# A change to a kernel

A Trainium2 kernel in raw Bass. Each change is traced through the code before it is run; then its result is given, and at the end why.

## The inputs

From the reference program:

~~~python
kernel_name = 'mk_gnn_resnorm_d1_gnn_r8_d4ac92'
_drawn_inputs = setup_inputs
def setup_inputs(seed: int=0):
    np.random.seed(seed)
    _w = jnp.asarray
    def _rec_inputs():
        import jax
        import jax.numpy as jnp
        _gk = jax.random.key(seed)
        x = -6.415e-05 + 1 * jax.random.normal(jax.random.fold_in(_gk, 1), (6250, 512), jnp.float32)
        _s = jax.random.randint(jax.random.fold_in(_gk, 2), (50000,), 0, 6250, jnp.int32)
        _d = jax.random.randint(jax.random.fold_in(_gk, 3), (50000,), 0, 6250, jnp.int32)
        _loop = jnp.arange(6250, dtype=jnp.int32)
        src = jnp.concatenate([_s, _d, _loop])
        dst = jnp.concatenate([_d, _s, _loop])
        _o = jnp.argsort(dst, stable=True)
        src = src[_o]
        dst = dst[_o]
        edge_type_8 = jax.random.randint(jax.random.fold_in(_gk, 12), (106250,), 0, 8, jnp.int32)
        return (x, src, dst, edge_type_8)
    x, src, dst, edge_type_8 = _rec_inputs()
    def _L0_gnn_setup():
        import jax, jax.numpy as jnp
        import numpy as np
        N_NODES = 2500
        N_EDGES = 40000
        N_REL = 8
        D_IN = 512
        D_OUT = 512
        key = jax.random.key(seed)
        k1, k2, k3, k4, k5 = jax.random.split(key, 5)
        x = jax.random.normal(k1, (N_NODES, D_IN), dtype=jnp.float32)
        W_self = jax.random.normal(k2, (D_OUT, D_IN), dtype=jnp.float32) * 0.05
        W_rel = jax.random.normal(k3, (N_REL, D_OUT, D_IN), dtype=jnp.float32) * 0.05
        bias = jnp.zeros((D_OUT,), dtype=jnp.float32)
        edge_index = jax.random.randint(k4, (2, N_EDGES), 0, N_NODES, dtype=jnp.int64)
        edge_type = jax.random.randint(k5, (N_EDGES,), 0, N_REL, dtype=jnp.int64)
        return {'x': x, 'W_self': W_self, 'W_rel': W_rel, 'bias': bias, 'edge_index': edge_index, 'edge_type': edge_type}
    _L0_gnn_all = _L0_gnn_setup()
    _L0_gnn_in = {k: v for k, v in _L0_gnn_all.items() if k in ('W_self', 'W_rel', 'bias')}
    del _L0_gnn_all
    return {'x': x, 'src': src, 'dst': dst, 'edge_type_8': edge_type_8, 'L0_gnn_W_self': _L0_gnn_in['W_self'], 'L0_gnn_W_rel': _L0_gnn_in['W_rel'], 'L0_gnn_bias': _L0_gnn_in['bias']}
def setup_inputs(seed=0):
    import zlib
    import numpy as np
    out = dict(_drawn_inputs(seed))
    spreads = {'L0_gnn_bias': (0.0, 0.1)}
    factors = {}
    for name, (base, spread) in spreads.items():
        noise = np.random.default_rng([zlib.crc32(name.encode()), seed]).standard_normal(out[name].shape)
        drawn = base * np.exp(spread * noise) if base else spread * noise
        out[name] = jnp.asarray(drawn.astype(out[name].dtype))
    for name, factor in factors.items():
        out[name] = (out[name] * factor).astype(out[name].dtype)
    return out
~~~

## The kernel

This version passes the check below. Parts that the changes do not touch are left out, as marked.

~~~python
import concourse.bass as bass
from concourse import mybir
from contextlib import ExitStack
def build_gnn(nc, x, src, dst, etype, w_self, w_rel, bias, out):
    f32, f16, i32 = mybir.dt.float32, mybir.dt.float16, mybir.dt.int32
    ALU, ACT, AX = mybir.AluOpType, mybir.ActivationFunctionType, mybir.AxisListType
    ds = bass.ds
    P = 128
    N, D = x.shape
    R = w_rel.shape[0]
    E = src.shape[0]
    KB = D // P
    NT = -(-N // P)
    LAST = N - (NT - 1) * P
    PAIRS = (NT - 1) // 2
    C = -(-E // P)
    C = -(-C // NT) * NT
    SC = C // NT
    E_LAST = E - (P - 1) * C
    CPT = -(-((E + NT * (P - 1)) // P) // NT)
    HALF = CPT // 2
    CG = -(-(CPT * NT) // P)
    NCP = CG * P
    GC = 16
    INVALID = float(P << 16)
    EPS = 1e-5
    SX, SW, SH, SWT = 2.0 ** 6, 2.0 ** 10, 2.0 ** 6, 2.0 ** 10
    ACC_ACT = NT * 2 // 5
    BANKS = 6
    HIST_END = 3
    KPT = 9
    K = HIST_END * 2 * KPT
    COUNT = 6
    SCAN = COUNT + NCP // GC // 8
    LOOK = SCAN + R // 2
    assert E_LAST > 0 and 2 * PAIRS + 1 == NT and CPT % BANKS == 0 and CPT % 2 == 0
    assert K > NT and LOOK + NCP // GC // 8 <= PAIRS and NCP % (8 * GC) == 0
    h = nc.dram_tensor("h_parts", [N * R, 2 * D], f16, kind="Internal").ap()
    h_rows = h.rearrange("(n r) d -> n (r d)", r=R)
    records = nc.dram_tensor("records", [C * P + P, 1], f32, kind="Internal").ap()
    rowids = nc.dram_tensor("sorted_rows", [NCP * P], f16, kind="Internal").ap()
    ctx = ExitStack()
    with ctx:
        def sb(name, shape, dt):
            return ctx.enter_context(nc.sbuf_tensor(name, shape, dt))
        def sem(name):
            return ctx.enter_context(nc.semaphore(name))
        wrel = sb("wrel", [P, R, KB, 2, D], f16)
        wself = sb("wself", [P, KB, 2, D], f16)
        xst = sb("xst", [P, 2, D], f32)
        xT = sb("xT", [P, 2, 2, KB * P], f16)
        arena = sb("arena", [P, NT * D], f32)
        gidx = sb("gidx", [P, NCP], i32)
        rowT = sb("rowT", [P, NCP], f16)
        wgt = sb("wgt", [P, NCP, 2], f32)
        onehot = sb("onehot", [P, BANKS, 2, P], f16)
        tile_i = sb("tile_i", [1, NCP], i32)
        ident = sb("ident", [P, P], f32)
        before = sb("before", [P, P], f32)
        ones = sb("ones", [P, P], f32)
        diag = sb("diag", [P, CG, P], f32)
        iota_row = sb("iota_row", [P, P], f16)
        iota_part = sb("iota_part", [P, 1], f32)
        iota_k = sb("iota_k", [P, K], f32)
        chunk_of = sb("chunk_of", [P, CG], f32)
        idx_a = sb("idx_a", [P, max(SC, CPT)], i32)
        rec_a = sb("rec_a", [P, SC], f32)
# ... lines 68 to 84 left out
        acc = arena[:, :].rearrange("p (t d) -> p t d", d=D)
        used = [0]
        def view(n, dt, at=None):
            size = {f32: 4, i32: 4, f16: 2}[dt] * n
            start = used[0] if at is None else at
            used[0] = start + size
            assert start % 4 == 0 and size % 4 == 0 and used[0] <= NT * D * 4, (start, size)
            v = arena[:, start // 4:(start + size) // 4]
            return v if dt == f32 else v.bitcast(dt)
        hst = view(2 * R * 2 * D, f16).rearrange("p (j r c d) -> p j r c d", j=2, r=R, c=2)
        counts_at = used[0]
        cnt = view(R * NCP, f32).rearrange("p (r c) -> p r c", r=R)
        inv = view(R * 2 * NCP, f16, at=counts_at).rearrange("p (r q c) -> p r q c", r=R, q=2)
        rel1 = view(NCP * R, f16).rearrange("p (c r) -> p c r", r=R)
        dbuf_at = used[0]
        D1 = view(2 * GC * P, f16).rearrange("p (j c d) -> p j c d", j=2, c=GC)
        rows_b = view(2 * GC * P, f16).rearrange("p (j c d) -> p j c d", j=2, c=GC)
        same_prev = view(NCP, f16)
        same_next = view(NCP, f16)
        run = view(NCP, f32)
        prod = view(GC * 2 * R, f32).rearrange("p (c r q) -> p c r q", q=2, r=R)
        wst = view(2 * KB * D, f32, at=0).rearrange("p (j b i) -> p j b i", j=2, b=KB)
        even = -(-(C + 1) // 2) * 2
        key = view(even, f16, at=counts_at)[:, 0:C + 1]
        onek = view(even, f16)[:, 0:C]
        cum = view(even, f16)[:, 0:C]
        onesc = view(even, f16)[:, 0:C]
# ... lines 112 to 117 left out
        tmp_i = view(C + 1, i32)
        pos_i = view(C, i32)
        assert used[0] <= dbuf_at
        slotc = view(NCP, f32, at=dbuf_at)
        slotc_i = view(NCP, i32)
        rowc = view(NCP, f16)
        rec_i = view(NCP, i32)
        relT = view(NCP, f32)
        tmpc = view(NCP, f32, at=dbuf_at)
        cmp = view(2 * CG * NT, f32, at=dbuf_at).rearrange("p (a g k) -> p a g k", a=2, g=CG)
        gath = wrel[:, 0:5].rearrange("p r k a d -> p (r k a d)")[:, 0:CPT * 2 * D].rearrange(
            "p (b q d) -> p b q d", b=CPT, q=2)
        dgrp = wrel[:, 5].rearrange("p k a d -> p (k a d)")[:, 0:2 * HALF * P].rearrange(
            "p (j c d) -> p j c d", j=2, c=HALF)
        stat = wrel[:, 6].rearrange("p k a d -> p (k a d)").bitcast(f32)
        stats = stat[:, 0:6 * NT].rearrange("p (t s) -> p t s", s=6)
        mean, var, rstd, nbias = (stat[:, (6 + n) * NT:(7 + n) * NT] for n in range(4))
        psT = [ctx.enter_context(nc.psum_tensor(f"psT{j}", [P, D], f32)) for j in range(2)]
        psH = [ctx.enter_context(nc.psum_tensor(f"psH{j}", [P, D], f32)) for j in range(4)]
        psM = [ctx.enter_context(nc.psum_tensor(f"psM{j}", [P, D], f32)) for j in range(2)]
        ps2 = psH + psM
        s_const = sem("consts_made")
# ... lines 140 to 144 left out
        s_w = [sem(f"w_loaded{j}") for j in range(2)]
# ... lines 146 to 148 left out
        s_dve = sem("dve_step")
# ... lines 150 to 165 left out
        s_stage = sem("scatter_staged")
        s_sc = [sem(f"scattered{j}") for j in range(SC)]
        s_slotg = sem("slots_gathered")
        s_rowc = sem("slots_masked")
        s_slotT = sem("slots_transposed")
        s_rowst = sem("rowids_stored")
        s_D1 = sem("row_one_hots_made")
        s_cnt = sem("group_counted")
        s_cntc = sem("counts_copied")
        s_inv = sem("inverses_made")
        s_rb = [sem(f"rows_broadcast{j}") for j in range(2)]
        s_DT = sem("transposed_one_hots_made")
        s_look = sem("group_looked_up")
        s_w8 = sem("weights_made")
        s_go = sem("pool_waits_passed")
        s_accz = sem("acc_initialised")
        s_idx = sem("indices_staged")
        s_g = [sem(f"gathered{b}") for b in range(CPT)]
        s_D = sem("edge_one_hots_made")
        s_S = sem("edge_weights_placed")
        s_mm = sem("chunk_summed")
        s_acc = sem("chunk_added")
        s_x2 = sem("x_reloaded")
        s_x2T = sem("x2_transposed")
        s_x2hi = sem("x2_high_made")
        s_x2lo = sem("x2_low_made")
        s_self = sem("self_summed")
        s_own = sem("self_landed")
        s_selfa = sem("self_added")
        s_mv = sem("moments_made")
        s_std = sem("deviation_made")
        s_rstd = sem("scales_made")
        s_y = [sem(f"normalised{j}") for j in range(2)]
        s_out = sem("out_stored")
        block = ctx.enter_context(nc.Block())
        def flat(t):
            return t.rearrange("p a b -> p (a b)")
        @block.sync
        def _(sp):
            sp.dma_start(wst[:, 0], w_rel[0].rearrange("(b p) i -> p b i", p=P)).then_inc(s_w[0], 16)
            sp.dma_start(wst[:, 1], w_rel[1].rearrange("(b p) i -> p b i", p=P)).then_inc(s_w[1], 16)
            sp.dma_start(xst[:, 0], x[0:P, :]).then_inc(s_x[0], 16)
            sp.dma_start(xst[:, 1], x[P:2 * P, :]).then_inc(s_x[1], 16)
            with sp.Fori(1, R // 2) as u:
                for j in range(2):
                    sp.wait_ge(s_wT, KB * (2 * u + j - 1))
                    sp.dma_start(wst[:, j], w_rel[ds(2 * u + j, 1)].rearrange("r (b p) i -> p (r b) i", p=P)).then_inc(s_w[j], 16)
            sp.wait_ge(s_wT, KB * (R - 1))
            sp.dma_start(wst[:, 0], w_self.rearrange("(b p) i -> p b i", p=P)).then_inc(s_w[0], 16)
            sp.wait_ge(s_blank, 1)
            sp.dma_start(dst_i[0:P - 1, :], bass.AP(tensor=dst.tensor, offset=dst.offset, ap=[[C, P - 1], [1, C + 1]])).then_inc(s_edges, 16)
            sp.dma_start(dst_i[P - 1:P, 0:E_LAST], dst[(P - 1) * C:E].rearrange("(p c) -> p c", p=1)).then_inc(s_edges, 16)
            for arr, buf in ((src, src_i), (etype, et_i)):
                sp.dma_start(buf[0:P - 1, :], arr[0:(P - 1) * C].rearrange("(p c) -> p c", c=C)).then_inc(s_edges, 16)
                sp.dma_start(buf[P - 1:P, 0:E_LAST], arr[(P - 1) * C:E].rearrange("(p c) -> p c", p=1)).then_inc(s_edges, 16)
            sp.dma_start(biasb[:], bias.rearrange("(o d) -> o d", o=1).broadcast_to([P, D])).then_inc(s_bias, 16)
            def store_h(t, j, n=P):
                sp.wait_ge(s_hlo, 4 + R * (t + 1))
                sp.dma_start(h_rows[ds(t * P, n), :],
                             hst[0:n, j].rearrange("p r c d -> p (r c d)")).then_inc(s_st[j], 16)
            with sp.Fori(0, PAIRS - 1) as u:
                for j in range(2):
                    t = 2 * u + j
                    sp.wait_ge(s_xT, t + 1)
                    sp.dma_start(xst[:, j], x[ds((t + 2) * P, P), :]).then_inc(s_x[j], 16)
                    store_h(t, j)
            sp.wait_ge(s_xT, NT - 2)
            sp.dma_start(xst[0:LAST, 0], x[(NT - 1) * P:N, :]).then_inc(s_x[0], 16)
            store_h(NT - 3, 0)
            store_h(NT - 2, 1)
            store_h(NT - 1, 0, LAST)
            with sp.Fori(0, NT - 1) as i:
                sp.wait_ge(s_selfa, i + 1)
                sp.dma_start(xst[:, 0], x[ds(i * P, P), :]).then_inc(s_x2, 16)
            sp.wait_ge(s_selfa, NT)
            sp.dma_start(xst[0:LAST, 0], x[(NT - 1) * P:N, :]).then_inc(s_x2, 16)
            with sp.Fori(0, PAIRS) as i:
                for j in range(2):
                    sp.wait_ge(s_y[j], i + 1)
                    sp.dma_start(out[ds((2 * i + j) * P, P), :], flat(acc[:, ds(2 * i + j, 1), :])).then_inc(s_out, 16)
            sp.wait_ge(s_y[0], PAIRS + 1)
            sp.dma_start(out[(NT - 1) * P:N, :], acc[0:LAST, NT - 1, :]).then_inc(s_out, 16)
            sp.wait_ge(s_out, 16 * NT)
        @block.tensor
        def _(pe):
            pe.wait_ge(s_const, 6)
            def w_transposes(j, n_w, g):
                pe.wait_ge(s_w[j], 16 * n_w)
                for k in range(KB):
                    pe.wait_ge(s_wlo, g + k + 1)
                    for b in range(KB):
                        last = nc.tensor.transpose(psH[k][:, b * P:(b + 1) * P], wst[:, j, b, k * P:(k + 1) * P], ident[:])
                    last.then_inc(s_wT, 1)
            with pe.Fori(0, R // 2) as u:
                for j in range(2):
                    w_transposes(j, u + 1, (2 * u + j) * KB)
            w_transposes(0, R // 2 + 1, R * KB)
            def x_transposes(j, n_x, t):
                pe.wait_ge(s_x[j], 16 * n_x)
                pe.wait_ge(s_xlo, t + 1)
                for k in range(KB):
                    last = nc.tensor.transpose(psT[j][:, k * P:(k + 1) * P], xst[:, j, k * P:(k + 1) * P], ident[:])
                last.then_inc(s_xT, 1)
            def products(bank, j, w):
                for k in range(KB):
                    hi, lo = xT[:, j, 0, k * P:(k + 1) * P], xT[:, j, 1, k * P:(k + 1) * P]
                    nc.tensor.matmul(bank[:], hi, w[:, k, 0, :], start=(k == 0), stop=False)
                    nc.tensor.matmul(bank[:], hi, w[:, k, 1, :], start=False, stop=False)
                    last = nc.tensor.matmul(bank[:], lo, w[:, k, 0, :], start=False, stop=(k == KB - 1))
                return last
            def tile_products(j, t, group=None, g0=0):
                pe.wait_ge(s_xlo, 2 + t + 1)
                for r in range(R):
                    pe.wait_ge(s_hlo, R * t + r + 1)
                    products(psH[r % 4], j, wrel[:, r]).then_inc(s_h, 1)
                    if group and r % 2:
                        group(g0 + r // 2, r // 2 % 2)
            def pair(u, mid=None, group=None, g0=0):
                x_transposes(1, u + 1, 2 * u + 1)
                tile_products(0, 2 * u, group, g0)
                x_transposes(0, u + 2, 2 * u + 2)
                if mid:
                    mid()
                tile_products(1, 2 * u + 1, group, g0 + 4)
            def totals():
                pe.wait_ge(s_hist, 1)
                nc.tensor.matmul(psM[0][:, 0:K], ones[:], hist[:], start=True, stop=True)
                nc.tensor.matmul(psM[0][:, K:K + 1], ones[:], unsorted[:], start=True, stop=True)
                nc.tensor.matmul(psM[1][:, 0:K], before[:], hist[:], start=True, stop=True).then_inc(s_tot, 1)
            def chunk_tiles():
                pe.wait_ge(s_tab, 1)
                for g in range(CG):
                    last = nc.tensor.matmul(psM[g // 4][:, (g % 4) * P:(g % 4 + 1) * P], ones[:], diag[:, g, :],
                                            start=True, stop=True)
                last.then_inc(s_tiles, 1)
            def slot_transposes():
                pe.wait_ge(s_rowc, 1)
                for g in range(CG):
                    last = nc.tensor.transpose(psM[g // 4][:, (g % 4) * P:(g % 4 + 1) * P], slotc[:, g * P:(g + 1) * P], ident[:])
                last.then_inc(s_slotT, 1)
            def count(g, j):
                pe.wait_ge(s_D1, g + 1)
                pe.wait_ge(s_cntc, g + 1)
                for c in range(GC):
                    last = nc.tensor.matmul(psM[j][:, c * R:(c + 1) * R], D1[:, j, c, :],
                                            flat(rel1[:, ds(g * GC + c, 1), :]), start=True, stop=True)
                last.then_inc(s_cnt, 1)
            def look_up(g, j):
                pe.wait_ge(s_DT, 2 + g + 1)
                pe.wait_ge(s_w8, g + 1)
                for c in range(GC):
                    last = nc.tensor.matmul(psM[j][:, c * 2 * R:(c + 1) * 2 * R], D1[:, j, c, :],
                                            inv[:, :, :, ds(g * GC + c, 1)].rearrange("p r q c -> p (r q c)"),
                                            start=True, stop=True)
                last.then_inc(s_look, 1)
            pe.wait_ge(s_wlo, KB + KB * (R + 1))
            x_transposes(0, 1, 0)
            with pe.Fori(0, HIST_END) as u:
                pair(u)
            pair(HIST_END, mid=totals)
# ... lines 326 to 336 left out
            with pe.Fori(0, NT) as i:
                for s in range(CPT):
                    c = CPT * i + s
                    if s == 5:
                        pe.wait_ge(s_x2, 16 * (i + 1))
                        pe.wait_ge(s_x2lo, i + 1)
                        for k in range(KB):
                            last = nc.tensor.transpose(psT[0][:, k * P:(k + 1) * P], xst[:, 0, k * P:(k + 1) * P], ident[:])
                        last.then_inc(s_x2T, 1)
                    b = s % BANKS
                    pe.wait_ge(s_S, HALF + c + 1)
                    pe.wait_ge(s_acc, c + 1)
                    pe.wait_ge(s_g[s], 16 * (i + 1))
# ... lines 350 to 358 left out
        def _(act):
            act.sem_inc(s_cntc, 2)
            def w_high(dest, g, k):
                act.wait_ge(s_wT, g + k + 1)
                nc.scalar.activation(dest, psH[k][:], ACT.Copy, scale=SW).then_inc(s_whi, 1)
# ... lines 364 to 368 left out
            def x_high(j, t, reused=True):
                act.wait_ge(s_xT, t + 1)
                if reused:
                    act.wait_ge(s_h, R * (t - 1))
                nc.scalar.activation(xT[:, j, 0, :], psT[j][:], ACT.Copy, scale=SX).then_inc(s_xhi, 1)
            def h_high(j, t, reused=True, group=None, g0=0):
                for r in range(R):
                    act.wait_ge(s_h, R * t + r + 1)
                    if r == 0 and reused:
                        act.wait_ge(s_st[j], 8 * (t - j))
                    nc.scalar.activation(hst[:, j, r, 0, :], psH[r % 4][:], ACT.Copy,
                                         scale=SH / (SX * SW)).then_inc(s_hhi, 1)
                    if group and r % 2:
                        group(g0 + r // 2, r // 2 % 2)
            def copy_counts(g, j):
                act.wait_ge(s_cnt, 2 + g + 1)
                nc.scalar.activation(cnt[:, :, ds(g * GC, GC)],
                                     psM[j][:, 0:GC * R].rearrange("p (c r) -> p r c", r=R), ACT.Copy).then_inc(s_cntc, 1)
            def pair(u, **kw):
                g0 = kw.pop("g0", 0)
                x_high(0, 2 * u + 2)
                h_high(1, 2 * u + 1, g0=g0, **kw)
                x_high(1, 2 * u + 3)
                h_high(0, 2 * u + 2, g0=g0 + 4, **kw)
# ... lines 393 to 419 left out
            act.wait_ge(s_st[1], 16 * PAIRS)
            act.wait_ge(s_w8, 2 + NCP // GC)
            with act.Fori(0, ACC_ACT) as i:
                nc.scalar.activation(flat(acc[:, ds(i, 1), :]), biasb[:], ACT.Copy).then_inc(s_accz, 1)
            with act.Fori(0, NT) as i:
                for s in range(CPT):
                    c = CPT * i + s
                    if s % HALF == 0:
                        act.wait_ge(s_D, 2 * i + s // HALF + 1)
                    act.wait_ge(s_mm, c + 1)
                    for q in range(2):
                        ins = nc.scalar.activation(onehot[:, s % BANKS, q, :], dgrp[:, s // HALF, s % HALF, :],
                                                   ACT.Copy, scale=wgt[:, ds(c, 1), q])
                    ins.then_inc(s_S, 1)
                    if s == 7:
                        act.wait_ge(s_x2T, i + 1)
                        act.wait_ge(s_selfa, i + 1)
                        nc.scalar.activation(xT[:, 0, 0, :], psT[0][:], ACT.Copy, scale=SX).then_inc(s_x2hi, 1)
            act.wait_ge(s_mv, 1)
            nc.scalar.activation(rstd, var, ACT.Sqrt).then_inc(s_std, 1)
            act.wait_ge(s_rstd, 1)
            with act.Fori(0, PAIRS) as i:
                row = flat(acc[:, ds(2 * i + 1, 1), :])
                nc.scalar.activation(row, row, ACT.Identity, bias=nbias[:, ds(2 * i + 1, 1)],
                                     scale=rstd[:, ds(2 * i + 1, 1)]).then_inc(s_y[1], 1)
        @block.gpsimd
        def _(pool):
            nc.gpsimd.memset(ident[:], 0.0).then_inc(s_clear, 1)
            nc.gpsimd.memset(before[:], 0.0).then_inc(s_clear, 1)
            pool.wait_ge(s_clear, 2)
            nc.gpsimd.affine_select(out=ident[:], in_=ident[:], compare_op=ALU.not_equal, fill=1.0, base=0,
                                    pattern=[[-1, P]], channel_multiplier=1).then_inc(s_const, 1)
            nc.gpsimd.affine_select(out=before[:], in_=before[:], compare_op=ALU.is_ge, fill=1.0, base=0,
                                    pattern=[[-1, P]], channel_multiplier=1).then_inc(s_const, 1)
            nc.gpsimd.memset(ones[:], 1.0).then_inc(s_const, 1)
            nc.gpsimd.memset(dst_i, NT * P).then_inc(s_const, 1)
            nc.gpsimd.memset(src_i, 0).then_inc(s_const, 1)
            nc.gpsimd.memset(et_i, 0).then_inc(s_const, 1)
            pool.wait_ge(s_const, 6)
            pool.sem_inc(s_blank, 1)
            nc.gpsimd.iota(iota_row[:], pattern=[[1, P]], base=0, channel_multiplier=0,
# ... lines 461 to 477 left out
                def scatter(i, first=False):
                    for c in range(0 if first else SC):
                        pool.wait_ge(s_sc[c], i * 16)
                    nc.gpsimd.tensor_copy(idx_a[:, 0:SC], pos_i[:, ds(i * SC, SC)]).then_inc(s_stage, 1)
                    nc.gpsimd.tensor_copy(rec_a[:], rec[:, ds(i * SC, SC)]).then_inc(s_stage, 1)
                    pool.wait_ge(s_stage, 2 * i + 2)
                    pool.sem_inc(s_go, 1)
                    for c in range(SC):
                        nc.gpsimd.indirect_dma_start(
                            out=records[:, :], out_offset=bass.IndirectOffsetOnAxis(ap=idx_a[:, c:c + 1], axis=0),
                            in_=rec_a[:, c:c + 1], in_offset=None).then_inc(s_sc[c], 16)
# ... lines 489 to 501 left out
            pool.dma_start(rowids.rearrange("(g p e) -> p g e", p=P, e=P),
                           rowc.rearrange("p (g e) -> p g e", g=CG)).then_inc(s_rowst, 16)
            pool.wait_ge(s_rowst, 16)
            pool.wait_ge(s_inv, 1)
            with pool.Fori(0, NCP // GC // 2) as i:
                for j in range(2):
                    pool.wait_ge(s_DT, 2 * i + j + 1)
                    pool.sem_inc(s_go, 1)
                    pool.dma_start(rows_b[:, j].rearrange("p c d -> p (c d)"),
                                   rowids[ds((2 * i + j) * (GC * P), GC * P)].rearrange("(o e) -> o e", o=1)
                                   .broadcast_to([P, GC * P])).then_inc(s_rb[j], 16)
            pool.wait_ge(s_st[0], 16 * (PAIRS + 1))
            pool.wait_ge(s_st[1], 16 * PAIRS)
            pool.wait_ge(s_w8, 2 + NCP // GC)
            def gathers(i, first=False):
                for a in range(2):
                    if not first:
                        pool.wait_ge(s_mm, BANKS + CPT * (i - 1) + (a + 1) * HALF)
                    nc.gpsimd.tensor_copy(idx_a[:, a * HALF:(a + 1) * HALF],
                                          gidx[:, ds(i * CPT + a * HALF, HALF)]).then_inc(s_idx, 1)
                    pool.wait_ge(s_idx, 2 * i + a + 1)
                    pool.sem_inc(s_go, 1)
                    for s in range(a * HALF, (a + 1) * HALF):
                        nc.gpsimd.indirect_dma_start(
                            out=gath[:, s].rearrange("p q d -> p (q d)"), out_offset=None, in_=h[:, :],
                            in_offset=bass.IndirectOffsetOnAxis(ap=idx_a[:, s:s + 1], axis=0)).then_inc(s_g[s], 16)
# ... lines 528 to 531 left out
        def _(dve):
            steps = Steps(dve, s_dve)
            step = steps.step
            V = nc.vector
# ... lines 536 to 548 left out
            steps.count += 3
            def w_low(dest, high, g, k):
                dve.wait_ge(s_whi, g + k + 1)
                V.scalar_tensor_tensor(out=dest, in0=psH[k][:], scalar=SW, in1=high,
                                       op0=ALU.mult, op1=ALU.subtract).then_inc(s_wlo, 1)
            with dve.Fori(0, R) as r:
                for k in range(KB):
                    w_low(wrel[:, ds(r, 1), k, 1, :].rearrange("p r d -> p (r d)"),
                          wrel[:, ds(r, 1), k, 0, :].rearrange("p r d -> p (r d)"), r * KB, k)
            for k in range(KB):
                w_low(wself[:, k, 1, :], wself[:, k, 0, :], R * KB, k)
            def x_low(j, t):
                dve.wait_ge(s_xhi, t + 1)
                V.scalar_tensor_tensor(out=xT[:, j, 1, :], in0=psT[j][:], scalar=SX, in1=xT[:, j, 0, :],
                                       op0=ALU.mult, op1=ALU.subtract).then_inc(s_xlo, 1)
            def h_low(j, t, after=None):
                for r in range(R):
                    dve.wait_ge(s_hhi, R * t + r + 1)
                    V.scalar_tensor_tensor(out=hst[:, j, r, 1, :], in0=psH[r % 4][:], scalar=SH / (SX * SW),
                                           in1=hst[:, j, r, 0, :], op0=ALU.mult, op1=ALU.subtract).then_inc(s_hlo, 1)
                    if after:
                        after(r)
            def pair(u, after=None):
                x_low(1, 2 * u + 1)
                h_low(0, 2 * u, after and (lambda r: after(0, r)))
                x_low(0, 2 * u + 2)
                h_low(1, 2 * u + 1, after and (lambda r: after(1, r)))
# ... lines 576 to 590 left out
                def count_keys(j, r):
                    for k in ((r, KPT - 1) if r == R - 1 else (r,)):
                        at = ds(2 * KPT * u + KPT * j + k, 1)
                        step(V.tensor_scalar(onek, key[:, 0:C], iota_k[:, at], 0.0, op0=ALU.is_equal, op1=ALU.add,
                                             accum_out=hist[:, at]))
# ... lines 596 to 612 left out
            def over_k(t):
                return t.unsqueeze(1).broadcast_to([P, CG, NT])
            def over_g(t):
                return t.unsqueeze(2).broadcast_to([P, CG, NT])
# ... lines 617 to 628 left out
            for g in range(CG):
                V.tensor_scalar(diag[:, g, :], ident[:], ctile[:, g:g + 1], None, op0=ALU.mult).then_inc(s_dve, 1)
            steps.count += CG - 1
            step(None)
# ... lines 633 to 646 left out
            with dve.Else():
                dve.nop()
            pair(HIST_END + 1)
            dve.wait_ge(s_tiles, 1)
            step(V.tensor_copy(run[:, 0:4 * P], psM[0][:]))
            step(V.tensor_copy(run[:, 4 * P:NCP], psM[1][:, 0:NCP - 4 * P]))
            step(V.tensor_copy(tile_i[:], run[0:1, :]))
            step(V.memset(same_prev, 0.0))
            step(V.memset(same_next, 0.0))
            step(V.tensor_tensor(same_prev[:, 1:NCP], run[:, 1:NCP], run[:, 0:NCP - 1], ALU.is_equal))
            step(V.tensor_tensor(same_next[:, 0:NCP - 1], run[:, 0:NCP - 1], run[:, 1:NCP], ALU.is_equal))
            dve.wait_ge(s_slotg, 16 * CG)
            slot3 = slotc.rearrange("p (g e) -> p g e", g=CG)
            valid3 = relT.rearrange("p (g e) -> p g e", g=CG)
# ... lines 661 to 666 left out
            step(V.tensor_copy(rowc, slotc_i))
            dve.sem_inc(s_rowc, 1)
            pair(HIST_END + 2)
            dve.wait_ge(s_slotT, 1)
            step(V.tensor_copy(rec_i[:, 0:4 * P], psM[0][:]))
            step(V.tensor_copy(rec_i[:, 4 * P:NCP], psM[1][:, 0:NCP - 4 * P]))
            step(V.tensor_scalar(gidx[:], rec_i, 65535, None, op0=ALU.bitwise_and))
            step(V.tensor_scalar(slotc_i, rec_i, R - 1, None, op0=ALU.bitwise_and))
            step(V.tensor_copy(relT, slotc_i))
            step(V.tensor_scalar(slotc_i, rec_i, 16, None, op0=ALU.arith_shift_right))
            step(V.tensor_copy(rowT[:], slotc_i))
            dve.wait_ge(s_recst, 32)
            step(V.tensor_tensor(rel1, relT.unsqueeze(2).broadcast_to([P, NCP, R]),
                                 iota_k[:, 0:R].unsqueeze(1).broadcast_to([P, NCP, R]), ALU.is_equal))
            dve.wait_ge(s_rowst, 16)
            def rows_one_hot(dest, c0, n):
                return V.tensor_tensor(dest, rowT[:, ds(c0, n)].unsqueeze(2).broadcast_to([P, n, P]),
                                       iota_row[:].unsqueeze(1).broadcast_to([P, n, P]), ALU.is_equal)
            with dve.Fori(COUNT, SCAN) as u:
                def one_hots(j, r):
                    if r % 2 == 0:
                        g = 8 * (u - COUNT) + 4 * j + r // 2
                        dve.wait_ge(s_cnt, g + 1)
                        rows_one_hot(D1[:, r // 2 % 2], g * GC, GC).then_inc(s_D1, 1)
                pair(u, one_hots)
            dve.wait_ge(s_cntc, 2 + NCP // GC)
            dve.wait_ge(s_cnt, 2 + NCP // GC)
            with dve.Fori(SCAN, LOOK) as u:
                steps.enter(u - SCAN, 2 * 8)
                def invert(j, r):
# ... lines 697 to 718 left out
            with dve.Fori(LOOK, PAIRS) as u:
                steps.enter(u - LOOK, 8)
                def weights(j, r):
                    g = 8 * (u - LOOK) + 4 * j + r // 2
                    q = r // 2 % 2
                    if r % 2 == 0:
                        dve.wait_ge(s_rb[q], 16 * (4 * (u - LOOK) + 2 * j + r // 4 + 1))
                        dve.wait_ge(s_look, g + 1)
                        V.tensor_scalar(D1[:, q], rows_b[:, q], iota_part[:, 0:1], None, op0=ALU.is_equal).then_inc(s_DT, 1)
                    else:
                        dve.wait_ge(s_look, 2 + g + 1)
                        step(V.tensor_tensor(prod, psM[q][:, 0:GC * 2 * R].rearrange("p (c r q) -> p c r q", q=2, r=R),
                                             rel1[:, ds(g * GC, GC), :].unsqueeze(3).broadcast_to([P, GC, R, 2]), ALU.mult))
                        V.tensor_reduce(wgt[:, ds(g * GC, GC), :], prod.rearrange("p c r q -> p c q r"),
                                        op=ALU.add, axis=AX.X).then_inc(s_w8, 1)
                pair(u, weights)
                steps.leave(PAIRS - LOOK)
            h_low(0, NT - 1)
            dve.wait_ge(s_h, R * NT)
            rows_one_hot(dgrp[:, 0], 0, HALF).then_inc(s_D, 1)
            dve.wait_ge(s_bias, 16)
            dve.wait_ge(s_st[0], 16 * (PAIRS + 1))
            dve.wait_ge(s_st[1], 16 * PAIRS)
            dve.wait_ge(s_w8, 2 + NCP // GC)
            with dve.Fori(ACC_ACT, NT) as i:
                V.tensor_copy(flat(acc[:, ds(i, 1), :]), biasb[:]).then_inc(s_accz, 1)
            dve.wait_ge(s_accz, NT)
            with dve.Fori(0, NT) as i:
                _, tiles = nc.values_load_multi_w_load_instructions(
                    tile_i[0:1, ds(CPT * i, CPT)], engines=(mybir.EngineType.DVE,), min_val=0, max_val=NT - 1)
                for s in range(CPT):
                    c = CPT * i + s
                    if s % HALF == 0:
                        a = s // HALF
                        dve.wait_ge(s_S, HALF * (2 * i + a + 1))
                        rows_one_hot(dgrp[:, 1 - a], c + HALF, HALF).then_inc(s_D, 1)
                    dve.wait_ge(s_mm, BANKS + c + 1)
                    dve.wait_ge(s_acc, BANKS + c)
                    row = flat(acc[:, ds(tiles[s], 1), :])
                    V.scalar_tensor_tensor(out=row, in0=ps2[s % BANKS][:], scalar=1.0 / (SH * SWT), in1=row,
                                           op0=ALU.mult, op1=ALU.add).then_inc(s_acc, 1)
                    if s == 9:
                        dve.wait_ge(s_x2hi, i + 1)
                        V.scalar_tensor_tensor(out=xT[:, 0, 1, :], in0=psT[0][:], scalar=SX, in1=xT[:, 0, 0, :],
                                               op0=ALU.mult, op1=ALU.subtract).then_inc(s_x2lo, 1)
                    if s == 16:
                        dve.wait_ge(s_self, i + 1)
                        dve.wait_ge(s_acc, BANKS + c + 1)
                        own = flat(acc[:, ds(i, 1), :])
                        V.scalar_tensor_tensor(out=own, in0=psT[1][:], scalar=1.0 / (SX * SW), in1=own,
                                               op0=ALU.mult, op1=ALU.add).then_inc(s_own, 1)
                        dve.wait_ge(s_own, i + 1)
                        V.tensor_tensor(own, own, xst[:, 0, :], ALU.add).then_inc(s_selfa, 1)
                        dve.wait_ge(s_selfa, 1 + i + 1)
            dve.wait_ge(s_acc, BANKS + CPT * NT)
            with dve.Fori(0, NT) as i:
                V.bn_stats(flat(stats[:, ds(i, 1), :]), flat(acc[:, ds(i, 1), :])).then_inc(s_dve, 1)
            steps.count += NT - 1
            step(None)
            m0, m1, q0, q1 = (stats[:, :, n] for n in (1, 4, 2, 5))
            step(V.tensor_tensor(mean, m0, m1, ALU.add))
            step(V.tensor_tensor(nbias, m0, m1, ALU.subtract))
# ... lines 781 to 790 left out
            with dve.Fori(0, PAIRS + 1) as i:
                row = flat(acc[:, ds(2 * i, 1), :])
                V.tensor_scalar(row, row, mean[:, ds(2 * i, 1)], rstd[:, ds(2 * i, 1)],
                                op0=ALU.subtract, op1=ALU.mult).then_inc(s_y[0], 1)
class Steps:
    def __init__(self, engine, semaphore):
        self.engine, self.semaphore = engine, semaphore
        self.count, self.before = 0, 0
    def step(self, instruction):
        self.count += 1
        if instruction is not None:
            instruction.then_inc(self.semaphore, 1)
        self.engine.wait_ge(self.semaphore, self.before + self.count)
    def enter(self, i, per):
        self.outside, self.per = self.count, per
        self.before = i * per
    def leave(self, turns):
        assert self.count - self.outside == self.per, (self.count, self.outside, self.per)
        self.count = self.outside + turns * self.per
        self.before = 0
def kernel(**inputs):
# ... lines 812 to 816 left out
    for name in ("x", "src", "dst", "edge_type_8", "L0_gnn_W_self", "L0_gnn_W_rel", "L0_gnn_bias"):
        a = np.ascontiguousarray(inputs[name])
        arrays["in_" + name] = a
        args.append(nc.dram_tensor("in_" + name, a.shape, mybir.dt.from_np(a.dtype), kind="ExternalInput").ap())
    out = nc.dram_tensor("out", arrays["in_x"].shape, mybir.dt.float32, kind="ExternalOutput").ap()
# ... lines 822 to 824 left out
~~~

## The check

Each version is built for the chip and then run in the instruction-level simulator with its race detector on. The run must end, and the outputs must be finite and agree with the reference within bounds. A version can fail by a data race, a semaphore race, a deadlock, NaN or inf, wrong values, a read of memory that it has not written, or a refusal by the build. The simulator fills memory that was never written with NaN and refuses most reads of bytes that still belong to an earlier tile.

## Change 1, to the kernel above

~~~diff
--- before.py
+++ after.py
@@ -19,6 +19,7 @@
     E_LAST = E - (P - 1) * C
     CPT = -(-((E + NT * (P - 1)) // P) // NT)
     HALF = CPT // 2
+    STREAM = CPT * NT // 2
     CG = -(-(CPT * NT) // P)
     NCP = CG * P
     GC = 16
@@ -49,16 +50,18 @@
         wself = sb("wself", [P, KB, 2, D], f16)
         xst = sb("xst", [P, 2, D], f32)
         xT = sb("xT", [P, 2, 2, KB * P], f16)
-        arena = sb("arena", [P, NT * D], f32)
-        gidx = sb("gidx", [P, NCP], i32)
+        arena = sb("arena", [P, (NT + 1) * D], f32)
+        gidx = sb("gidx", [P, CPT * NT], i32)
         rowT = sb("rowT", [P, NCP], f16)
         wgt = sb("wgt", [P, NCP, 2], f32)
         onehot = sb("onehot", [P, BANKS, 2, P], f16)
-        tile_i = sb("tile_i", [1, NCP], i32)
+        rowP = sb("rowP", [P, CPT * NT + HALF], f16)
+        tile_i = sb("tile_i", [1, CPT * NT], i32)
+        shared_i = sb("shared_i", [1, 1], i32)
+        gap = sb("gap", [1, 1], f32)
         ident = sb("ident", [P, P], f32)
         before = sb("before", [P, P], f32)
         ones = sb("ones", [P, P], f32)
-        diag = sb("diag", [P, CG, P], f32)
         iota_row = sb("iota_row", [P, P], f16)
         iota_part = sb("iota_part", [P, 1], f32)
         iota_k = sb("iota_k", [P, K], f32)
@@ -88,7 +91,7 @@
             size = {f32: 4, i32: 4, f16: 2}[dt] * n
             start = used[0] if at is None else at
             used[0] = start + size
-            assert start % 4 == 0 and size % 4 == 0 and used[0] <= NT * D * 4, (start, size)
+            assert start % 4 == 0 and size % 4 == 0 and used[0] <= (NT + 1) * D * 4, (start, size)
             v = arena[:, start // 4:(start + size) // 4]
             return v if dt == f32 else v.bitcast(dt)
         hst = view(2 * R * 2 * D, f16).rearrange("p (j r c d) -> p j r c d", j=2, r=R, c=2)
@@ -102,6 +105,8 @@
         same_prev = view(NCP, f16)
         same_next = view(NCP, f16)
         run = view(NCP, f32)
+        relg = view(2 * GC * R, f16).rearrange("p (j c r) -> p j c r", j=2, r=R)
+        invg = view(2 * GC * 2 * R, f16).rearrange("p (j c q) -> p j c q", j=2, q=2 * R)
         prod = view(GC * 2 * R, f32).rearrange("p (c r q) -> p c r q", q=2, r=R)
         wst = view(2 * KB * D, f32, at=0).rearrange("p (j b i) -> p j b i", j=2, b=KB)
         even = -(-(C + 1) // 2) * 2
@@ -121,15 +126,17 @@
         slotc = view(NCP, f32, at=dbuf_at)
         slotc_i = view(NCP, i32)
         rowc = view(NCP, f16)
+        rec_at = used[0]
         rec_i = view(NCP, i32)
         relT = view(NCP, f32)
+        diag = view(NCP, f32, at=rec_at).rearrange("p (g e) -> p g e", g=CG)
         tmpc = view(NCP, f32, at=dbuf_at)
         cmp = view(2 * CG * NT, f32, at=dbuf_at).rearrange("p (a g k) -> p a g k", a=2, g=CG)
         gath = wrel[:, 0:5].rearrange("p r k a d -> p (r k a d)")[:, 0:CPT * 2 * D].rearrange(
             "p (b q d) -> p b q d", b=CPT, q=2)
         dgrp = wrel[:, 5].rearrange("p k a d -> p (k a d)")[:, 0:2 * HALF * P].rearrange(
             "p (j c d) -> p j c d", j=2, c=HALF)
-        stat = wrel[:, 6].rearrange("p k a d -> p (k a d)").bitcast(f32)
+        stat = wrel[:, 7].rearrange("p k a d -> p (k a d)").bitcast(f32)
         stats = stat[:, 0:6 * NT].rearrange("p (t s) -> p t s", s=6)
         mean, var, rstd, nbias = (stat[:, (6 + n) * NT:(7 + n) * NT] for n in range(4))
         psT = [ctx.enter_context(nc.psum_tensor(f"psT{j}", [P, D], f32)) for j in range(2)]
@@ -169,11 +176,13 @@
         s_rowc = sem("slots_masked")
         s_slotT = sem("slots_transposed")
         s_rowst = sem("rowids_stored")
-        s_D1 = sem("row_one_hots_made")
+        s_folded = sem("identity_added")
+        s_D1 = sem("count_operands_made")
         s_cnt = sem("group_counted")
         s_cntc = sem("counts_copied")
         s_inv = sem("inverses_made")
         s_rb = [sem(f"rows_broadcast{j}") for j in range(2)]
+        s_invg = sem("group_inverses_copied")
         s_DT = sem("transposed_one_hots_made")
         s_look = sem("group_looked_up")
         s_w8 = sem("weights_made")
@@ -190,7 +199,7 @@
         s_x2hi = sem("x2_high_made")
         s_x2lo = sem("x2_low_made")
         s_self = sem("self_summed")
-        s_own = sem("self_landed")
+        s_merged = sem("spare_added")
         s_selfa = sem("self_added")
         s_mv = sem("moments_made")
         s_std = sem("deviation_made")
@@ -235,9 +244,9 @@
             store_h(NT - 2, 1)
             store_h(NT - 1, 0, LAST)
             with sp.Fori(0, NT - 1) as i:
-                sp.wait_ge(s_selfa, i + 1)
+                sp.wait_ge(s_x2lo, i + 1)
                 sp.dma_start(xst[:, 0], x[ds(i * P, P), :]).then_inc(s_x2, 16)
-            sp.wait_ge(s_selfa, NT)
+            sp.wait_ge(s_x2lo, NT)
             sp.dma_start(xst[0:LAST, 0], x[(NT - 1) * P:N, :]).then_inc(s_x2, 16)
             with sp.Fori(0, PAIRS) as i:
                 for j in range(2):
@@ -259,6 +268,7 @@
             with pe.Fori(0, R // 2) as u:
                 for j in range(2):
                     w_transposes(j, u + 1, (2 * u + j) * KB)
+            pe.wait_ge(s_folded, KB)
             w_transposes(0, R // 2 + 1, R * KB)
             def x_transposes(j, n_x, t):
                 pe.wait_ge(s_x[j], 16 * n_x)
@@ -304,19 +314,19 @@
                     last = nc.tensor.transpose(psM[g // 4][:, (g % 4) * P:(g % 4 + 1) * P], slotc[:, g * P:(g + 1) * P], ident[:])
                 last.then_inc(s_slotT, 1)
             def count(g, j):
-                pe.wait_ge(s_D1, g + 1)
+                pe.wait_ge(s_D1, 2 * g + 2)
                 pe.wait_ge(s_cntc, g + 1)
                 for c in range(GC):
                     last = nc.tensor.matmul(psM[j][:, c * R:(c + 1) * R], D1[:, j, c, :],
-                                            flat(rel1[:, ds(g * GC + c, 1), :]), start=True, stop=True)
+                                            relg[:, j, c, :], start=True, stop=True)
                 last.then_inc(s_cnt, 1)
             def look_up(g, j):
                 pe.wait_ge(s_DT, 2 + g + 1)
+                pe.wait_ge(s_invg, g + 1)
                 pe.wait_ge(s_w8, g + 1)
                 for c in range(GC):
                     last = nc.tensor.matmul(psM[j][:, c * 2 * R:(c + 1) * 2 * R], D1[:, j, c, :],
-                                            inv[:, :, :, ds(g * GC + c, 1)].rearrange("p r q c -> p (r q c)"),
-                                            start=True, stop=True)
+                                            invg[:, j, c, :], start=True, stop=True)
                 last.then_inc(s_look, 1)
             pe.wait_ge(s_wlo, KB + KB * (R + 1))
             x_transposes(0, 1, 0)
@@ -510,6 +520,10 @@
                     pool.dma_start(rows_b[:, j].rearrange("p c d -> p (c d)"),
                                    rowids[ds((2 * i + j) * (GC * P), GC * P)].rearrange("(o e) -> o e", o=1)
                                    .broadcast_to([P, GC * P])).then_inc(s_rb[j], 16)
+                    pool.wait_ge(s_look, 2 * i + j + 1)
+                    nc.gpsimd.tensor_copy(invg[:, j].rearrange("p c q -> p q c"),
+                                          inv[:, :, :, ds((2 * i + j) * GC, GC)].rearrange("p r q c -> p (r q) c")
+                                          ).then_inc(s_invg, 1)
             pool.wait_ge(s_st[0], 16 * (PAIRS + 1))
             pool.wait_ge(s_st[1], 16 * PAIRS)
             pool.wait_ge(s_w8, 2 + NCP // GC)
@@ -555,6 +569,11 @@
                 for k in range(KB):
                     w_low(wrel[:, ds(r, 1), k, 1, :].rearrange("p r d -> p (r d)"),
                           wrel[:, ds(r, 1), k, 0, :].rearrange("p r d -> p (r d)"), r * KB, k)
+            dve.wait_ge(s_const, 3)
+            dve.wait_ge(s_w[0], 16 * (R // 2 + 1))
+            for b in range(KB):
+                block_b = wst[:, 0, b, b * P:(b + 1) * P]
+                V.tensor_tensor(block_b, block_b, ident[:], ALU.add).then_inc(s_folded, 1)
             for k in range(KB):
                 w_low(wself[:, k, 1, :], wself[:, k, 0, :], R * KB, k)
             def x_low(j, t):
@@ -650,7 +669,14 @@
             dve.wait_ge(s_tiles, 1)
             step(V.tensor_copy(run[:, 0:4 * P], psM[0][:]))
             step(V.tensor_copy(run[:, 4 * P:NCP], psM[1][:, 0:NCP - 4 * P]))
-            step(V.tensor_copy(tile_i[:], run[0:1, :]))
+            tiles_p = tile_i.rearrange("o (m b) -> o b m", b=2)
+            first, second = run[0:1, 0:STREAM], run[0:1, STREAM:2 * STREAM]
+            shared = run[0:1, STREAM - 1:STREAM]
+            step(V.tensor_copy(tiles_p[:, 0], first))
+            step(V.tensor_copy(shared_i[:], shared))
+            step(V.tensor_scalar(gap[:], shared, -1.0, float(NT), op0=ALU.mult, op1=ALU.add))
+            step(V.tensor_scalar(tmpc[0:1, 0:STREAM], second, shared, None, op0=ALU.is_equal))
+            step(V.scalar_tensor_tensor(out=tiles_p[:, 1], in0=tmpc[0:1, 0:STREAM], scalar=gap[:], in1=second, op0=ALU.mult, op1=ALU.add))
             step(V.memset(same_prev, 0.0))
             step(V.memset(same_next, 0.0))
             step(V.tensor_tensor(same_prev[:, 1:NCP], run[:, 1:NCP], run[:, 0:NCP - 1], ALU.is_equal))
@@ -670,23 +696,28 @@
             dve.wait_ge(s_slotT, 1)
             step(V.tensor_copy(rec_i[:, 0:4 * P], psM[0][:]))
             step(V.tensor_copy(rec_i[:, 4 * P:NCP], psM[1][:, 0:NCP - 4 * P]))
-            step(V.tensor_scalar(gidx[:], rec_i, 65535, None, op0=ALU.bitwise_and))
+            step(V.tensor_scalar(gidx.rearrange("p (m b) -> p b m", b=2),
+                                 rec_i[:, 0:2 * STREAM].rearrange("p (b m) -> p b m", b=2), 65535, None, op0=ALU.bitwise_and))
             step(V.tensor_scalar(slotc_i, rec_i, R - 1, None, op0=ALU.bitwise_and))
             step(V.tensor_copy(relT, slotc_i))
             step(V.tensor_scalar(slotc_i, rec_i, 16, None, op0=ALU.arith_shift_right))
             step(V.tensor_copy(rowT[:], slotc_i))
+            step(V.memset(rowP[:, CPT * NT:], 0.0))
+            step(V.tensor_copy(rowP[:, 0:CPT * NT].rearrange("p (m b) -> p b m", b=2),
+                               slotc_i[:, 0:2 * STREAM].rearrange("p (b m) -> p b m", b=2)))
             dve.wait_ge(s_recst, 32)
             step(V.tensor_tensor(rel1, relT.unsqueeze(2).broadcast_to([P, NCP, R]),
                                  iota_k[:, 0:R].unsqueeze(1).broadcast_to([P, NCP, R]), ALU.is_equal))
             dve.wait_ge(s_rowst, 16)
-            def rows_one_hot(dest, c0, n):
-                return V.tensor_tensor(dest, rowT[:, ds(c0, n)].unsqueeze(2).broadcast_to([P, n, P]),
+            def rows_one_hot(dest, c0, n, rows=rowT):
+                return V.tensor_tensor(dest, rows[:, ds(c0, n)].unsqueeze(2).broadcast_to([P, n, P]),
                                        iota_row[:].unsqueeze(1).broadcast_to([P, n, P]), ALU.is_equal)
             with dve.Fori(COUNT, SCAN) as u:
                 def one_hots(j, r):
                     if r % 2 == 0:
                         g = 8 * (u - COUNT) + 4 * j + r // 2
                         dve.wait_ge(s_cnt, g + 1)
+                        V.tensor_copy(relg[:, r // 2 % 2], rel1[:, ds(g * GC, GC), :]).then_inc(s_D1, 1)
                         rows_one_hot(D1[:, r // 2 % 2], g * GC, GC).then_inc(s_D1, 1)
                 pair(u, one_hots)
             dve.wait_ge(s_cntc, 2 + NCP // GC)
@@ -735,25 +766,27 @@
                 steps.leave(PAIRS - LOOK)
             h_low(0, NT - 1)
             dve.wait_ge(s_h, R * NT)
-            rows_one_hot(dgrp[:, 0], 0, HALF).then_inc(s_D, 1)
+            rows_one_hot(dgrp[:, 0], 0, HALF, rowP).then_inc(s_D, 1)
             dve.wait_ge(s_bias, 16)
             dve.wait_ge(s_st[0], 16 * (PAIRS + 1))
             dve.wait_ge(s_st[1], 16 * PAIRS)
             dve.wait_ge(s_w8, 2 + NCP // GC)
             with dve.Fori(ACC_ACT, NT) as i:
                 V.tensor_copy(flat(acc[:, ds(i, 1), :]), biasb[:]).then_inc(s_accz, 1)
-            dve.wait_ge(s_accz, NT)
+            V.memset(acc[:, NT, :], 0.0).then_inc(s_accz, 1)
+            dve.wait_ge(s_accz, NT + 1)
             with dve.Fori(0, NT) as i:
                 _, tiles = nc.values_load_multi_w_load_instructions(
-                    tile_i[0:1, ds(CPT * i, CPT)], engines=(mybir.EngineType.DVE,), min_val=0, max_val=NT - 1)
+                    tile_i[0:1, ds(CPT * i, CPT)], engines=(mybir.EngineType.DVE,), min_val=0, max_val=NT,
+                    skip_runtime_bounds_check_because="the chunk tables hold tiles up to NT - 1, and NT for the spare")
                 for s in range(CPT):
                     c = CPT * i + s
                     if s % HALF == 0:
                         a = s // HALF
                         dve.wait_ge(s_S, HALF * (2 * i + a + 1))
-                        rows_one_hot(dgrp[:, 1 - a], c + HALF, HALF).then_inc(s_D, 1)
+                        rows_one_hot(dgrp[:, 1 - a], c + HALF, HALF, rowP).then_inc(s_D, 1)
                     dve.wait_ge(s_mm, BANKS + c + 1)
-                    dve.wait_ge(s_acc, BANKS + c)
+                    dve.wait_ge(s_acc, BANKS - 1 + c)
                     row = flat(acc[:, ds(tiles[s], 1), :])
                     V.scalar_tensor_tensor(out=row, in0=ps2[s % BANKS][:], scalar=1.0 / (SH * SWT), in1=row,
                                            op0=ALU.mult, op1=ALU.add).then_inc(s_acc, 1)
@@ -766,11 +799,13 @@
                         dve.wait_ge(s_acc, BANKS + c + 1)
                         own = flat(acc[:, ds(i, 1), :])
                         V.scalar_tensor_tensor(out=own, in0=psT[1][:], scalar=1.0 / (SX * SW), in1=own,
-                                               op0=ALU.mult, op1=ALU.add).then_inc(s_own, 1)
-                        dve.wait_ge(s_own, i + 1)
-                        V.tensor_tensor(own, own, xst[:, 0, :], ALU.add).then_inc(s_selfa, 1)
+                                               op0=ALU.mult, op1=ALU.add).then_inc(s_selfa, 1)
                         dve.wait_ge(s_selfa, 1 + i + 1)
             dve.wait_ge(s_acc, BANKS + CPT * NT)
+            shared_tile = dve.value_load(shared_i[0:1, 0:1], min_val=0, max_val=NT - 1)
+            shared_acc = flat(acc[:, ds(shared_tile, 1), :])
+            V.tensor_tensor(shared_acc, shared_acc, acc[:, NT, :], ALU.add).then_inc(s_merged, 1)
+            dve.wait_ge(s_merged, 1)
             with dve.Fori(0, NT) as i:
                 V.bn_stats(flat(stats[:, ds(i, 1), :]), flat(acc[:, ds(i, 1), :])).then_inc(s_dve, 1)
             steps.count += NT - 1
~~~

### Trace

1. The hunks, in the diff's order.
 - New `STREAM`; arena grows by one tile, and `gidx` and `tile_i` shrink to CPT*NT columns.
 - New `rowP`, `shared_i`, `gap`; `diag` becomes an arena view.
 - New arena views `relg` and `invg`; `stat` moves from `wrel[:, 6]` to `wrel[:, 7]`.
 - Semaphores: `s_folded`, `s_invg`, `s_merged` are added, `s_own` is removed.
 - SP reloads x behind `s_x2lo` instead of `s_selfa`; PE waits on `s_folded`.
 - `count` and `look_up` read `relg` and `invg`; Pool fills `invg`.
 - DVE adds the identity to `w_self`.
 - DVE builds permuted `tile_i`, `gidx` and `rowP`.
 - One-hots in the main loop use `rowP`; there is a spare accumulator tile NT; the `s_acc` wait is weaker by one; x is no longer added separately; a merge comes at the end.

2. Constants. N=6250 gives NT=49, LAST=106, PAIRS=24. C=833, SC=17. CPT=ceil(878/49)=18, HALF=9, CPT*NT=882, STREAM=441, CG=7, NCP=896.

3. Arena bytes. `hst` ends at 32768, `cnt`/`inv` at 61440, `rel1` at 75776 (dbuf_at). `D1` ends at 83968, `rows_b` at 92160, `same_prev` at 93952, `same_next` at 95744, `run` at 99328. `relg` takes 512 to 99840, `invg` 1024 to 100864, `prod` 1024 to 101888. The limit is 50*2048=102400, so the assertion holds. `diag` lies at 84736..88320, over `rec_i` only; `rec_i` is written after `s_slotT`, later than the `s_tiles` wait that ends PE's reading of `diag`.

4. Does folding the identity race or block? The loads on `s_w[0]` are the first, u=1,2,3 and `w_self`: five, so 80 = 16*(4+1). DVE waits for 80 and for `s_const` 3, whose first increment is `ident`. PE has already issued the transposes for all eight relations, on which DVE's `w_low` trips rest. PE then waits for `s_folded` 4. Block b adds ident at rows b*P+p, columns b*P+p, the diagonal of W, so x(W+I)^T supplies the dropped x. No cycle.

5. Does the x reload hang at i=0? SP waits `s_x2lo >= 1`, and PE's unchanged line at s==5 also waits `pe.wait_ge(s_x2lo, i + 1)` before the first transposes. For the passing code to start, that semaphore must begin at 1. Load i therefore waits for the low half of trip i-1, which follows PE's reads of `xst[:, 0]`. For load 0, `store_h(NT - 1, 0, LAST)` came earlier on SP with its wait on `s_hlo`, after the old transposes. Closed.

6. `relg` and `invg`. For group g, DVE makes two `s_D1` increments and PE waits 2g+2; the slot is reused behind `s_cnt >= g+1`, which starts at 2. Pool copies `invg` behind `s_look >= g+1`, also starting at 2, and PE waits `s_invg >= g+1`. Both copies are 16-bit SBUF operands, legal on their engines. They match the matmuls' shapes, [P, 8] and [P, 16].

7. Scratch `tmpc[0:1, 0:STREAM]` starts at dbuf_at, the same bytes as `slotc` on partition 0. Could the slot gather write `slotc` meanwhile? DVE's `dve.wait_ge(s_slotg, 16 * CG)` comes after the scratch use. The gather and its waits are in the omitted Pool lines. This remains an unresolved possible race.

8. Tile order. `tile_i` viewed "o (m b) -> o b m" puts chunk b*441+m at position 2m+b. Position 0 holds chunk 0, position 1 chunk 441, position 2 chunk 1, position 440 chunk 220, position 881 chunk 881. Chunks of the second stream whose tile equals the shared one become shared + (49 - shared) = 49, the spare tile.

9. Is `s_acc >= BANKS - 1 + c` enough? It ensures that the update at c-2 has landed. Updates c-1 and c come from opposite streams: first-stream tiles are at most the shared tile, second-stream ones are above it or 49. They never name one tile. At s==16 the wait `BANKS + c + 1` precedes `own`, and `s_selfa` is awaited before s==17. The value 49 is within the load's max. The spare is cleared before `s_accz >= 50` (19+30+1). It is merged after `s_acc` 888, and `s_merged` is awaited before `bn_stats`. Sound.

10. Do all per-chunk tables follow the new order? `gidx` is written through "p (m b) -> p b m", and Pool reads it at i*CPT + a*HALF: position order. `rowP` is permuted likewise, and `dgrp` is made from it at c + HALF. `tile_i` too. The fourth table is `wgt`. Its writer is `V.tensor_reduce(wgt[:, ds(g * GC, GC), :], ...)`, with g*GC in chunk order, from `rel1`, `inv` and `rowids`, all in chunk order. The diff does not touch it.

11. The reader of `wgt` is ACT: `nc.scalar.activation(onehot[:, s % BANKS, q, :], dgrp[:, s // HALF, s % HALF, :], ACT.Copy, scale=wgt[:, ds(c, 1), q])`, with c = CPT*i+s. It is unchanged as well. Trip i=0, s=0: chunk 0 with weight column 0, which agrees. s=1: rows and gathered h of chunk 441, but weight column 1, which belongs to chunk 1. s=2: chunk 1 with column 2. Trip i=24, s=8: c=440 is chunk 220 with column 440. Last, c=881: chunk 881 with column 881, which agrees. Nearly every position between takes another chunk's weights.

12. Do the weights differ enough? They are the looked-up inverse counts of a row and relation. With about 17 incoming edges per node over 8 relations, the counts vary around 2, so the inverses differ from slot to slot. A padded slot can also receive a nonzero weight, and a real edge a padding one. The sums are finite but wrong across the nodes, and the normalisation by row statistics does not undo a mixture of edges. `wgt` is fully written in 0..895, so no NaN follows from the index.

13. `stat` in `wrel[:, 7]` takes 10*49*4=1960 bytes of 8192, apart from `gath` (0:5) and `dgrp` (5). Its bytes are first written through `stat` after the products. Closed.

14. Weighing. The mismatch in steps 10 and 11 is certain on every schedule. The scratch overlap in step 7 would come earlier, as a race, but it rests on omitted waits. The forecast is a run that ends with finite, wrong outputs from misplaced edge weights.

Verdict before the run: it gives wrong values (chance of passing: 4 in 100).

### Result

The version failed with a data race.

~~~text
RaceCondition: Single-core race (core 0)
WRITE(arena) without proper synchronization with prior op WRITE(arena) that updates slots_gathered to 16, but this WRITE only waited on slots_gathered >= 0. The prior op is SDMA packets on SWDGE queue 0 (qPoolDynamic) engines 0,1,2,3,4,5,6,7,8,9,10,11,12,13,14,15 (#2 on engine 0).
Prior Instruction I-4064 :  PL DMACopy out=[dt.float32@arena_set+18944:[[25600, 128], [1, 128]]] in=[dt.float32@records_set:[[1, 106752], [1, 1]], dt.int32@estart_i_set:[[7, 128], [1, 1]], R[Pool_last_index_4062]] queue=qPoolDynamic mode=Copy oob_is_err=True cce_op=AluOpType.bypass single_packet=False ant_dge_precooked=False  update:S[slots_gathered]+=16
Current Instruction I-4899 : DVE TensorScalarPtr wait:S[dve_step]>=102 out=[dt.float32@arena_set+18944:[[25600, 1], [1, 441]]] in=[dt.float32@arena_set+24377:[[25600, 1], [1, 441]], dt.float32@arena_set+24376:[[25600, 1], [1, 1]]] op0=AluOpType.is_equal reverse0=False op1=AluOpType.bypass reverse1=False apply_transpose=False is_tensor_scalar_addr=False is_scalar_tensor_tensor=False is_tensor_tensor_scan=False negate_second_output=False  update:S[dve_step]++1
~~~

## Trying a fix

Step 7 found it: I-4899 writes `tmpc`, arena word 18944, where I-4064 gathers slots, without having waited for that gather; a wait for the gather ahead of the scratch would let scratch destroy slots, so here the mask gets other bytes. Step 11's `wgt` mismatch lies behind it; ACT must read chunk order.

~~~diff
--- before.py
+++ after.py
@@ -440,5 +440,5 @@
                     for q in range(2):
                         ins = nc.scalar.activation(onehot[:, s % BANKS, q, :], dgrp[:, s // HALF, s % HALF, :],
-                                                   ACT.Copy, scale=wgt[:, ds(c, 1), q])
+                                                   ACT.Copy, scale=wgt[:, ds(STREAM * (s % 2) + HALF * i + s // 2, 1), q])
                     ins.then_inc(s_S, 1)
                     if s == 7:
@@ -676,6 +676,6 @@
             step(V.tensor_copy(shared_i[:], shared))
             step(V.tensor_scalar(gap[:], shared, -1.0, float(NT), op0=ALU.mult, op1=ALU.add))
-            step(V.tensor_scalar(tmpc[0:1, 0:STREAM], second, shared, None, op0=ALU.is_equal))
-            step(V.scalar_tensor_tensor(out=tiles_p[:, 1], in0=tmpc[0:1, 0:STREAM], scalar=gap[:], in1=second, op0=ALU.mult, op1=ALU.add))
+            step(V.tensor_scalar(same_prev[0:1, 0:STREAM], second, shared, None, op0=ALU.is_equal))
+            step(V.scalar_tensor_tensor(out=tiles_p[:, 1], in0=same_prev[0:1, 0:STREAM], scalar=gap[:], in1=second, op0=ALU.mult, op1=ALU.add))
             step(V.memset(same_prev, 0.0))
             step(V.memset(same_next, 0.0))
~~~

`same_prev` lies at bytes 92160 to 93952, past `slotc` and `relT`; its memset follows the scratch through `step`. A 0 or 1 is exact in f16. Position 18i+s holds chunk 441*(s%2)+9i+s//2, so weights now match `gidx` and `rowP`, with columns at most 881. The main risk is a later fault in the reordered accumulation or in left-out lines, which the early stop kept unseen. Chance of passing: 85 in 100.

The patched version passed the check.

The run confirms the two hunks together: no race was reported and the outputs agree; neither hunk was tested alone, and the patched version was not run on a chip. The patch cures the race by giving the mask bytes outside `slotc`, adds no wait, and keeps the change's two streams and the overlap with the gather. The Pool lines of the slot gather are left out and the message prints only one of its DMAs; that the others also stay inside `slotc` is inferred. That the old weight index alone gives wrong values follows from the code, not from a run.

## Why change 1 failed

The deciding rule is that a write over a DMA's destination must be ordered against that DMA, either after its completion or before its issue, and the Trainium skill's page on DMA says that only the full semaphore count means the data has landed. Before the change, DVE copied `tile_i` straight from `run`, so nothing there touched the slots ahead of `s_slotg`.

On a chip the harm depends on the schedule (not run). If the gather lands first, the scratch overwrites the first 441 slot columns on partition 0. If it lands between the two scratch instructions, `tiles_p[:, 1]` can be wrong.

The trace in hindsight. Step 7 closed with "This remains an unresolved possible race", and step 14 ranked it second because "it rests on omitted waits". The printed DVE lines from `dve.wait_ge(s_tiles, 1)` to `dve.wait_ge(s_slotg, 16 * CG)` increment only `s_dve`, and no dedicated signal there tells Pool that the scratch is finished. The overlap deserved first place, the more so as step 14 saw that it would come earlier than the weights. The forecast of step 14, a run that ends with wrong outputs, was false.

Step 3 says that `diag` lies over `rec_i` only. It also lies inside `rows_b`, bytes 83968 to 92160. That slip is harmless, since Pool fills `rows_b` only after `s_inv`. That `s_inv` rises after PE has read `diag` is inferred from its name, because its increment is in left-out lines.

Steps 10 and 11 are right by the code about a second fault, which the race stopped the run from reaching. The patched version picks the weight column of the chunk that stands at each position. The failing version's wrong values were not shown by a run.

To carry over. When a change borrows an aliased view as scratch, list the DMAs that write the same bytes under another name. If their data is still needed, a wait before the scratch cures the race but lets the scratch destroy that data, so finish the scratch before the DMA is issued and order the issue behind it, or put the scratch behind the last read of that data, or choose bytes that no pending DMA writes; in each case the bytes must hold nothing still to be read.
